# A change to a kernel

A Trainium2 kernel in raw Bass. Each change is traced through the code before it is run; then its result is given, and at the end why.

## The inputs

The reference program's inputs, by name, type and shape:

~~~text
x: float32 [32, 256, 256]
ctx_1024: float32 [32, 120, 256]
mask_S2_ik0: int32 [120]
L0_attn_Wq: float32 [256, 256]
L0_attn_bq: float32 [256]
L0_attn_Wk: float32 [256, 256]
L0_attn_bk: float32 [256]
L0_attn_Wv: float32 [256, 256]
L0_attn_bv: float32 [256]
L0_attn_Wo: float32 [256, 256]
L0_attn_bo: float32 [256]
L0_attn_Wq_lsr: float32 [16, 16, 32]
L0_attn_Wk_lsr: float32 [16, 16, 32]
L0_xattn_qkv_w: float32 [768, 256]
L0_xattn_proj_w: float32 [256, 256]
L0_xattn_proj_b: float32 [256]
L0_ffn_W_r: float32 [256, 256]
L0_ffn_W_k: float32 [256, 256]
L0_ffn_W_v: float32 [256, 256]
L0_ffn_mu_r: float32 [256]
L0_ffn_mu_k: float32 [256]
~~~

## The kernel

This version passes the check below. Parts that the changes do not touch are left out, as marked.

~~~python
from contextlib import ExitStack
import concourse.bass as bass
from concourse import mybir
F32 = mybir.dt.float32
F32R = mybir.dt.float32r
BF16 = mybir.dt.bfloat16
F16 = mybir.dt.float16
I32 = mybir.dt.int32
ALU = mybir.AluOpType
ACT = mybir.ActivationFunctionType
AX_X = mybir.AxisListType.X
P = 128
RING = 3
HEADS, DH, RANK = 16, 16, 32
EPS = 1e-5
MASKED = -1e30
LN2_12 = 8.317766166719343
XATTN_HEADS = 8
IN, SCORES, PROBS, CROSS, FFN = range(5)
LAST_SKEW = FFN
# ... lines 21 to 34 left out
def decoder_layer(nc, x, ctx_in, mask_in, Wq, bq, Wk, bk, Wv, bv, Wo, bo, Wq_lsr, Wk_lsr,
                  qkv_w, proj_w, proj_b, W_r, W_k, W_v, mu_r, mu_k, out):
    B, T, C = x.shape
    M = ctx_in.shape[1]
    NT, KC = T // P, C // P
    XSCALE = float(C // XATTN_HEADS) ** -0.5
    assert NT == 2 and KC == 2 and M <= P and C == HEADS * DH
    es = ExitStack()
    with es:
        def sb(name, shape, dt=F32):
            return es.enter_context(nc.sbuf_tensor(name, shape, dt))
        def ps(name, shape, dt=F32):
            return es.enter_context(nc.psum_tensor(name, shape, dt))
        def sem(name):
            return es.enter_context(nc.semaphore(name))
        ident = sb("ident", [P, P])
        identb = sb("identb", [P, P], BF16)
        mask_s = sb("mask_s", [P, 4, P], BF16)
        mask_t = sb("mask_t", [P, 4, P], BF16)
        ones_row = sb("ones_row", [1, P])
        neg_half = sb("neg_half", [P, NT])
# ... lines 56 to 61 stand in the diff
        turned_names = ["Wk", "Wv", "Wo", "Wxv", "Wp", "Wr", "Wkf", "Wvf"]
        SPLIT = ("Wq", "Wk", "Wv", "Wo", "Wr", "Wkf", "Wvf")
        wT = {n: sb("T_" + n, [P, KC, C]) for n in turned_names if n not in SPLIT}
        w_hi = {n: sb("hi_" + n, [P, KC, C], F32R) for n in SPLIT}
        w_lo = {n: sb("lo_" + n, [P, KC, C], F32R) for n in SPLIT}
        wx_fold = sb("wx_fold", [P, KC, C])
        cols = sb("cols", [P, 5, KC])
        BQ, BK, BV, MUR, MUK = range(5)
        bq_fold = sb("bq_fold", [P, KC])
        c1 = sb("c1", [P, C])
        pb_rep = sb("pb_rep", [P, C])
        mask_i = sb("mask_i", [M, 1], I32)
        keep = sb("keep", [M, 1])
        x_in = sb("x_in", [P, NT, C])
        xT = [[sb(f"xT_{part}{r}", [P, KC, T], F32R) for part in ("hi", "lo")] for r in range(RING)]
        parts = [sb(f"parts{s}", [P, KC, 2, T], F32R) for s in range(2)]
# ... lines 78 to 84 stand in the diff
        p_hi = [sb(f"p_hi{i}", [P, 1024], F16) for i in range(6)]
        p_lo = [sb(f"p_lo{i}", [P, 1024], F16) for i in range(6)]
        lsrT = p32[0][0:RANK, 0:512].rearrange("r (s a p) -> r s a p", s=2, a=KC)
        lsr_prod = p32[0][:, 512:768].rearrange("p (a b) -> p a b", a=KC)
        bv_rep = p32[0][:, 768:1024].rearrange("p (a b) -> p a b", a=KC)
        lsr = p32[1][:, 0:128].rearrange("p (s a r) -> p s a r", s=2, a=KC)
        block_diag = p32[1][:, 128:256]
        rows = p32[1][0:1, 256:768].rearrange("o (i c) -> o i c", i=2)
        raw = {n: t[:].bitcast(F32).rearrange("p (a c) -> p a c", a=KC) for n, t in zip(raw_names, p_hi + p_lo)}
        o_sum = sb("o_sum", [P, NT, HEADS // 2, DH + 1])
        o_rec = sb("o_rec", [P, NT, HEADS // 2])
        y = sb("y", [P, NT, HEADS, DH])
        yT = [sb("yT_" + part, [P, KC, T], F32R) for part in ("hi", "lo")]
# ... lines 98 to 103 left out
        sum2 = sb("sum2", [P, NT, C])
# ... lines 105 to 111 left out
        x1 = sum1
        x1p = sum1
        x1T = sb("x1T", [P, KC, T])
        s2_max = sb("s2_max", [P, NT])
        s2_neg = sb("s2_neg", [P, NT])
        s2_sum = sb("s2_sum", [P, NT])
        s2_rec = sb("s2_rec", [P, NT])
        a_exp = sb("a_exp", [P, NT, M])
# ... lines 120 to 134 stand in the diff
                       for r in range(RING)] for s in range(2)]
        ps_s = ps("ps_s", [P, 1024])
        ps_t = ps("ps_t", [P, 1024])
        ps_o = ps("ps_o", [P, NT, 512])
        ps_m = [ps(f"ps_m{i}", [P, 512]) for i in range(2)]
        setup_banks = [t for w in (ps_s, ps_t) for t in (w[:, 0:512], w[:, 512:1024])] + [ps_o[:, 0, :], ps_o[:, 1, :]]
        def sems(*names):
            return {n: sem(n) for n in names}
        filled = sems(*["f_" + n for n in ("xT", "q", "k", "v", "mT", "yT", "z1", "x1T", "s2", "g", "z2", "ctxT",
                                           "kx", "vx", "x2T", "k3", "r3", "v3")])
# ... lines 145 to 152 stand in the diff
        max_done = [sem(f"max_done{c}") for c in range(6)]
        p_hi_done = [sem(f"p_hi_done{c}") for c in range(6)]
# ... lines 155 to 167 stand in the diff
        offset_done = [sem(f"offset_done{i}") for i in range(3)]
        x_loaded = sem("x_loaded")
        parts_saved = [[sem(f"parts_saved{s}_{r}") for r in range(RING)] for s in range(2)]
        stack_loaded = [sem(f"stack_loaded{r}") for r in range(RING)]
        shift_loaded = [sem(f"shift_loaded{r}") for r in range(RING)]
        ctx_loaded = sem("ctx_loaded")
        x_res_loaded = sem("x_res_loaded")
        out_saved = sem("out_saved")
# ... lines 176 to 181 left out
        consts_ready = sem("consts_ready")
        consts_step = sem("consts_step")
        dve_consts = sem("dve_consts")
        ident_ready = sem("ident_ready")
        block_diag_ready = sem("block_diag_ready")
        v_zeroed = sem("v_zeroed")
        w_split = sem("w_split")
        setup_filled = sem("setup_filled")
        setup_taken = sem("setup_taken")
        def wait(eng, s, count):
# ... lines 192 to 200 stand in the diff
        ]
        WHERE = {u[0]: (bank, i) for bank in range(2) for i, u in enumerate(BANK_USERS[bank])}
        def bank_of(what):
            return ps_m[WHERE[what][0]]
        def bank_free(pe, what, turn, at):
            bank, i = WHERE[what]
            users = BANK_USERS[bank]
            for back in range(1, 3 * len(users)):
# ... lines 209 to 221 left out
        def column(c, h):
            width = P if c in NARROW else T
# ... lines 224 to 228 left out
        def flat(t):
            return t[:].rearrange("p a b -> p (a b)")
# ... lines 231 to 247 left out
        def _(sp):
# ... lines 249 to 252 left out
            def load_column(i, v, loaded):
                with nc.allow_non_contiguous_dma(reason="256 values to a column"):
                    sp.dma_start(cols[:, i, :], v.rearrange("(a p) -> p a", p=P)).then_inc(loaded, 16)
# ... lines 256 to 262 left out
            for i, v in ((BV, bv), (MUR, mu_r), (MUK, mu_k)):
# ... lines 264 to 272 left out
            def step(turn, at):
                if live(turn, at, IN) and not (isinstance(turn, int) and turn == at == 0):
                    load_x(Batch(turn, at, IN))
                at = at - 1
                b = Batch(turn, at, IN)
                if live(turn, at, PROBS):
                    c = Batch(turn, at, PROBS)
                    wait(sp, v_["sum1_done"], c.n)
                    sp.dma_start(x_res[:], tokens(x, c.n).rearrange("(j p) c -> p j c", p=P)).then_inc(x_res_loaded, 16)
                if live(turn, at, IN):
                    if b.static and b.n == 0:
                        sp.wait_ge(consts_ready, 1)
                    if not b.static or b.n >= 3:
                        before_it = Batch(turn, at - 3, IN)
                        sp.wait_ge(t_filled, before_it.chunks_done(T_ORDER, T_ORDER[-1]))
                    for s, ready, which in ((0, "q_lo", (0, 0, 1)), (1, "k_lo", (0, 1, 0))):
                        sp.wait_ge(v_[ready], b.n + 1)
# ... lines 290 to 298 left out
                if live(turn, at, SCORES):
                    c = Batch(turn, at, SCORES)
                    wait(sp, filled["f_ctxT"], c.n)
                    sp.dma_start(ctx_sb[:], tokens(ctx_in, c.n)).then_inc(ctx_loaded, 16)
                if live(turn, at, SCORES):
                    c = Batch(turn, at, SCORES)
                    sp.wait_ge(v_["shift_lo"], c.n + 1)
                    for g in range(2):
                        for part in range(2):
                            r0 = 64 * g + ONES_ROW + part
                            sp.dma_start(stack[0][c.slot][r0:r0 + 1].bitcast(F32),
                                         shift_parts[8 * g:8 * g + 8, part, :].bitcast(F32)).then_inc(shift_loaded[c.slot], 16)
                if live(turn, at, FFN):
                    c = Batch(turn, at, FFN)
# ... lines 313 to 318 left out
        def _(pe):
# ... lines 320 to 359 left out
            for a in range(KC):
                last = nc.tensor.matmul(bank[:, a:a + 1], lsr_prod[:, a, :], cols[:, BQ, a:a + 1], start=True, stop=True)
            last.then_inc(setup_filled, 1)
            pe.wait_ge(setup_taken, SETUP_FIRST)
            def other_weights():
# ... lines 365 to 376 left out
                pe.wait_ge(consts_ready, 1)
# ... lines 378 to 382 left out
                nc.tensor.matmul(bank[:, 0:C], ones_row[:], rows[:, 0, :], start=False, stop=True).then_inc(setup_filled, 1)
                bank = setup_bank()
                nc.tensor.matmul(bank[:, 0:C], ones_row[:], rows[:, 1, :], start=True, stop=True).then_inc(setup_filled, 1)
                assert bank_no[0] == SETUP_TOTAL
                pe.wait_ge(setup_taken, SETUP_TOTAL)
            def turn_tiles(bank, src):
                for k in range(KC):
                    for j in range(NT):
                        last = nc.tensor.transpose(bank[:, k * T + j * P:k * T + (j + 1) * P],
# ... lines 392 to 408 left out
            def rows_out_split(bank, w, src):
                for a in range(KC):
                    terms = [(ww[:, k, a * P:(a + 1) * P], ss[:, k, :]) for k in range(KC) for ww, ss in split_terms(w, src)]
                    for e, (ww, ss) in enumerate(terms):
                        last = nc.tensor.matmul(bank[:, a * T:(a + 1) * T], ww, ss, start=(e == 0),
# ... lines 414 to 422 left out
            def scores(b, c, target, free, free_count, done, left, right, mask):
# ... lines 424 to 426 left out
                width, col = (P, rows_at) if c in NARROW else (T, 0)
# ... lines 428 to 446 left out
                last.then_inc(done, 1)
            def step(turn, at):
                A, Sb, Pb, X, F = (Batch(turn, at, s) for s in range(5))
                on = [live(turn, at, s) for s in range(5)]
                def S(c):
                    if on[SCORES]:
                        if c == S_ORDER[0]:
                            pe.wait_ge(stack_loaded[Sb.slot], Sb.dma_count(12))
                        prev, count = before(S_ORDER, c, Sb)
                        scores(Sb, c, ps_s, max_done[prev], count, s_filled, stack[0], stack[1], mask_s)
                def Tr(c):
                    if on[PROBS]:
# ... lines 459 to 461 left out
                        scores(Pb, c, ps_t, exp_done[prev], count, t_filled, stack[1], stack[0], mask_t)
                def PV(half):
                    if not on[PROBS]:
# ... lines 465 to 467 left out
                    if half == 0:
                        pe.wait_ge(g_["v_lo"], b.n + 1)
# ... lines 470 to 486 left out
                if on[IN]:
                    bank = bank_free(pe, "xT", turn, at)
# ... lines 489 to 491 left out
                if on[CROSS]:
# ... lines 493 to 497 left out
                if on[IN]:
                    bank = bank_free(pe, "q", turn, at)
                    pe.wait_ge(v_["xT_lo"], A.n + 1)
                    rows_out_split(bank, "Wq", xT[A.slot]).then_inc(filled["f_q"], 1)
                Tr(2)
                if on[CROSS]:
                    bank = bank_free(pe, "z1", turn, at)
                    pe.wait_ge(v_["yT_lo"], X.n + 1)
# ... lines 506 to 508 left out
                if on[FFN]:
                    bank = bank_free(pe, "x2T", turn, at)
                    pe.wait_ge(a_["x2_ready"], F.n + 1)
                    turn_tiles(bank, x2).then_inc(filled["f_x2T"], 1)
                if on[IN]:
                    bank = bank_free(pe, "k", turn, at)
                    rows_out_split(bank, "Wk", xT[A.slot]).then_inc(filled["f_k"], 1)
                S(1)
                Tr(1)
                if on[CROSS]:
# ... lines 519 to 521 left out
                if on[SCORES]:
                    bank = bank_free(pe, "v", turn, at)
                    pe.wait_ge(v_["xT_lo"], Sb.n + 1)
                    tokens_out_split(bank, xT[Sb.slot], "Wv").then_inc(filled["f_v"], 1)
                S(4)
                Tr(4)
                if on[CROSS]:
                    bank = bank_free(pe, "s2", turn, at)
                    pe.wait_ge(a_["x1T_ready"], X.n + 1)
                    pe.wait_ge(a_["kxT_ready"], X.n + 1)
# ... lines 532 to 536 left out
                if on[FFN]:
                    bank = bank_free(pe, "k3", turn, at)
                    pe.wait_ge(v_["xk_lo"], F.n + 1)
                    rows_out_split(bank, "Wkf", xk).then_inc(filled["f_k3"], 1)
                S(5)
                Tr(5)
                if on[FFN]:
                    bank = bank_free(pe, "r3", turn, at)
                    pe.wait_ge(g_["xr_lo"], F.n + 1)
# ... lines 546 to 552 stand in the diff
                    last.then_inc(filled["f_g"], 1)
                if on[SCORES]:
                    bank = bank_free(pe, "mT", turn, at)
                    pe.wait_ge(max_done[5], Sb.n + 1)
                    for i in range(NT):
                        last = nc.tensor.transpose(bank[0:HEADS, i * P:(i + 1) * P],
                                                   row_max[:, i].rearrange("p g j -> p (g j)"), ident[:])
                    last.then_inc(filled["f_mT"], 1)
                PV(0)
                if on[PROBS]:
# ... lines 563 to 568 left out
                if on[FFN]:
                    bank = bank_free(pe, "v3", turn, at)
                    pe.wait_ge(v_["k_act_lo"], F.n + 1)
                    tokens_out_split(bank, k_act, "Wvf").then_inc(filled["f_v3"], 1)
                if on[CROSS]:
                    bank = bank_free(pe, "z2", turn, at)
                    pe.wait_ge(a_["g_ready"], X.n + 1)
                    pe.wait_ge(a_["vx_ready"], X.n + 1)
# ... lines 577 to 581 left out
                if on[PROBS]:
                    bank = bank_free(pe, "kx", turn, at)
                    pe.wait_ge(a_["ctxT_ready"], Pb.n + 1)
                    rows_out(bank, wx_fold, ctxT).then_inc(filled["f_kx"], 1)
                if on[PROBS]:
# ... lines 587 to 589 left out
        @block.scalar
        def _(act):
            def step(turn, at):
                A, Sb, Pb, X, F = (Batch(turn, at, s) for s in range(5))
                on = [live(turn, at, s) for s in range(5)]
                def exp(c):
                    if not on[PROBS]:
                        return
                    i = T_ORDER.index(c)
# ... lines 599 to 605 stand in the diff
                    if not prev.static or prev.n >= 0:
                        act.wait_ge(parts_saved[s][prev.slot], prev.dma_count(1))
                    bank = ps_m[WHERE[what][0]]
                    for a in range(KC):
# ... lines 610 to 615 stand in the diff
                        last = nc.scalar.activation(dst[:, j, :], src[:, j, :], ACT.Identity, bias=offset[i][:, j:j + 1],
                                                    scale=rstd[i][:, j:j + 1])
                    last.then_inc(a_[done], 1)
                def copy_high(c):
                    if on[PROBS]:
                        act.wait_ge(exp_done[c], Pb.n + 1)
                        wait(act, o_filled[1], Pb.n)
                        nc.scalar.copy(p_hi[c][:], p32[T_ORDER.index(c) % 3][:]).then_inc(p_hi_done[c], 1)
                if on[IN]:
                    act.wait_ge(filled["f_xT"], A.n + 1)
                    wait(act, filled["f_v"], A.n - 2)
                    nc.scalar.copy(flat(xT[A.slot][0]), bank_of("xT")[:]).then_inc(a_["xT_hi"], 1)
                if on[CROSS]:
                    act.wait_ge(filled["f_yT"], X.n + 1)
                    wait(act, filled["f_z1"], X.n)
                    nc.scalar.copy(flat(yT[0]), bank_of("yT")[:]).then_inc(a_["yT_hi"], 1)
                X1, F1 = Batch(turn, at - 1, CROSS), Batch(turn, at - 1, FFN)
                exp(0)
                if live(turn, at - 1, CROSS):
                    wait(act, v_["sum3_done"], X1.n)
                    normalise(1, X1, x2, sum2, "x2_ready")
                if on[IN]:
                    split_hi(A, 0, "q_hi", [bq_fold[:, a:a + 1] for a in range(KC)], "q")
                exp(2)
                if live(turn, at - 1, FFN):
                    act.wait_ge(offset_done[2], F1.n + 1)
                    for j in range(NT):
                        nc.scalar.activation(x3[:, j, :], sum3[:, j, :], ACT.Identity, bias=offset[2][:, j:j + 1],
# ... lines 644 to 652 stand in the diff
                if on[CROSS]:
                    wait(act, filled["f_x1T"], X.n)
                    normalise(0, X, x1, sum1, "x1_ready")
                exp(1)
                if on[FFN]:
                    act.wait_ge(v_["xk_ready"], F.n + 1)
                    wait(act, filled["f_k3"], F.n)
                    nc.scalar.copy(xk[0][:], xk_f32).then_inc(a_["xk_hi"], 1)
                if on[CROSS]:
                    act.wait_ge(filled["f_x1T"], X.n + 1)
                    wait(act, filled["f_s2"], X.n)
                    wait(act, v_["k_act_lo"], F.n)
                    nc.scalar.copy(flat(x1T), bank_of("x1T")[:]).then_inc(a_["x1T_ready"], 1)
                if on[SCORES]:
                    act.wait_ge(filled["f_v"], Sb.n + 1)
                    wait(act, o_filled[1], Sb.n - 2)
                    for j in range(NT):
                        last = nc.scalar.copy(v_parts[Sb.slot][:, j, :, 0, 0:DH],
                                              bank_of("v")[:, j * C:(j + 1) * C].rearrange("p (h d) -> p h d", h=HEADS))
                    last.then_inc(a_["v_hi"], 1)
                if on[FFN]:
                    act.wait_ge(v_["xr_ready"], F.n + 1)
                    wait(act, filled["f_r3"], F.n)
                    nc.scalar.copy(flat(xr[0]), flat(xr_f32)).then_inc(a_["xr_hi"], 1)
                exp(4)
# ... lines 678 to 684 stand in the diff
                    last.then_inc(a_["a_exp_done"], 1)
                if on[FFN]:
                    act.wait_ge(filled["f_k3"], F.n + 1)
                    wait(act, filled["f_v3"], F.n)
                    nc.scalar.activation(flat(k_act_f32), bank_of("k3")[:], ACT.Relu).then_inc(a_["k_relu_done"], 1)
                if on[FFN]:
                    act.wait_ge(a_["k_relu_done"], F.n + 1)
# ... lines 692 to 697 stand in the diff
                    nc.scalar.activation(flat(r_tanh), bank_of("r3")[:], ACT.Tanh, scale=0.5) \
                        .then_inc(a_["r_tanh_done"], 1)
                if on[FFN]:
                    act.wait_ge(a_["k_act_ready"], F.n + 1)
                    wait(act, filled["f_v3"], F.n)
                    nc.scalar.copy(flat(k_act[0]), flat(k_act_f32)).then_inc(a_["k_act_hi"], 1)
                if on[CROSS]:
                    act.wait_ge(filled["f_g"], X.n + 1)
                    wait(act, filled["f_z2"], X.n)
                    nc.scalar.activation(g_sb[:], bank_of("g")[0:M, 0:C], ACT.Copy, scale=keep[:]) \
                        .then_inc(a_["g_ready"], 1)
                copy_high(5)
                if on[SCORES]:
                    act.wait_ge(v_["v_rest_done"], Sb.n + 1)
                    for j in range(NT):
                        last = nc.scalar.copy(v_parts[Sb.slot][:, j, :, 1, 0:DH],
                                              v_rest[:, j, :].rearrange("p (h d) -> p h d", h=HEADS))
                    last.then_inc(a_["v_mid"], 1)
                if on[PROBS]:
                    act.wait_ge(filled["f_ctxT"], Pb.n + 1)
                    wait(act, filled["f_vx"], Pb.n)
                    nc.scalar.copy(flat(ctxT), bank_of("ctxT")[:, 0:KC * M]).then_inc(a_["ctxT_ready"], 1)
                    act.wait_ge(filled["f_kx"], Pb.n + 1)
                    wait(act, filled["f_s2"], Pb.n - 2)
                    nc.scalar.copy(flat(kxT[Pb.slot]), bank_of("kx")[:, 0:KC * M]).then_inc(a_["kxT_ready"], 1)
                if on[PROBS]:
                    act.wait_ge(filled["f_vx"], Pb.n + 1)
# ... lines 725 to 730 stand in the diff
            taken, splits = [0], [0]
            def setup_take():
                n = taken[0]
                dve.wait_ge(setup_filled, n + 1)
                taken[0] += 1
                return setup_banks[n % len(setup_banks)]
            def split_bank(n):
                bank = setup_take()
                nc.vector.tensor_copy(flat(w_hi[n]), bank).then_inc(w_split, 1)
                splits[0] += 1
                dve.wait_ge(w_split, splits[0])
                nc.vector.tensor_tensor(flat(w_lo[n]), bank, flat(w_hi[n]).bitcast(F32), ALU.subtract) \
                    .then_inc(setup_taken, 1)
            def copy_bank(dst):
                bank = setup_take()
                nc.vector.tensor_copy(dst, bank[:, 0:dst.shape[-1]]).then_inc(setup_taken, 1)
# ... lines 747 to 753 left out
            nc.vector.tensor_copy(p32[0][0:RANK, 0:512], bank[0:RANK, :]).then_inc(setup_taken, 1)
# ... lines 755 to 757 left out
            for a in range(KC):
                last = nc.vector.scalar_tensor_tensor(lsr_prod[:, a, :], bank[:, a * P:(a + 1) * P], float(RANK) ** -0.5,
                                                      block_diag, op0=ALU.mult, op1=ALU.mult)
            last.then_inc(setup_taken, 1)
            split_bank("Wq")
            copy_bank(bq_fold[:])
            assert taken[0] == SETUP_FIRST
            dve.wait_ge(setup_taken, SETUP_FIRST)
# ... lines 766 to 771 stand in the diff
                for n in turned_names[1:]:
                    if n in SPLIT:
                        split_bank(n)
                    else:
                        copy_bank(flat(wT[n]))
                copy_bank(flat(wx_fold))
                copy_bank(c1[:])
                copy_bank(pb_rep[:])
                assert taken[0] == SETUP_TOTAL
                dve.wait_ge(setup_taken, SETUP_TOTAL)
                dve.wait_ge(consts_ready, 1)
            def step(turn, at):
                A, Sb, Pb, X, F = (Batch(turn, at, s) for s in range(5))
                on = [live(turn, at, s) for s in range(5)]
                def row_maxima(c):
                    if not on[SCORES]:
                        return
                    dve.wait_ge(s_filled, Sb.chunks_done(S_ORDER, c))
                    if c == S_ORDER[0]:
                        wait(dve, filled["f_mT"], Sb.n)
# ... lines 792 to 797 left out
                def high_part(c):
                    if not on[PROBS]:
                        return
                    dve.wait_ge(exp_done[c], Pb.n + 1)
                    half = c if c in NARROW else (c - 2) // 2
                    wait(dve, o_filled[half], Pb.n)
                    nc.vector.tensor_copy(p_hi[c][:], p32[T_ORDER.index(c) % 3][:]).then_inc(p_hi_done[c], 1)
                def split_lo(b, s, hi, lo, bias, what):
                    dve.wait_ge(a_[hi], b.n + 1)
                    bank = ps_m[WHERE[what][0]]
                    for a in range(KC):
                        last = nc.vector.scalar_tensor_tensor(parts[s][:, a, 1, :], bank[:, a * T:(a + 1) * T], bias[a],
                                                              parts[s][:, a, 0, :].bitcast(F32),
                                                              op0=ALU.add, op1=ALU.subtract)
# ... lines 812 to 824 left out
                def attention_sums(half):
                    if not on[PROBS]:
# ... lines 827 to 830 left out
                    for i in range(NT):
                        nc.vector.tensor_reduce(o_sum[:, i],
                                                ps_o[:, i, 0:8 * 3 * (DH + 1)].rearrange("p (h a d) -> p h d a", h=8, a=3),
                                                AX_X, ALU.add).then_inc(o_summed[half], 1)
                    dve.wait_ge(o_summed[half], (b.n + 1) * 2)
                    nc.vector.reciprocal(o_rec[:], o_sum[:, :, :, DH]).then_inc(o_inverse[half], 1)
                def attention_out(half):
                    if not on[PROBS]:
                        return
                    b = Pb
                    dve.wait_ge(o_inverse[half], b.n + 1)
                    wait(dve, filled["f_yT"], b.n)
                    for i in range(NT):
# ... lines 844 to 853 stand in the diff
                    nc.vector.tensor_tensor(t[1][:], value[:], t[0][:].bitcast(F32), ALU.subtract).then_inc(v_[lo], 1)
                def turned_lo(b, what, dst, used):
                    dve.wait_ge(a_[what + "_hi"], b.n + 1)
                    wait(dve, *used)
                    nc.vector.tensor_tensor(flat(dst[1]), bank_of(what)[:], flat(dst[0]).bitcast(F32), ALU.subtract) \
                        .then_inc(v_[what + "_lo"], 1)
                if on[IN]:
                    turned_lo(A, "xT", xT[A.slot], (filled["f_v"], A.n - 2))
                row_maxima(0)
                if on[CROSS]:
                    turned_lo(X, "yT", yT, (filled["f_z1"], X.n))
                if live(turn, at - 1, FFN):
                    stats(2, Batch(turn, at - 1, FFN), sum3, v_["sum3_done"])
                high_part(0)
                row_maxima(2)
                if on[IN]:
                    split_lo(A, 0, "q_hi", "q_lo", [bq_fold[:, a:a + 1] for a in range(KC)], "q")
                if on[CROSS]:
                    dve.wait_ge(filled["f_z1"], X.n + 1)
                    dve.wait_ge(g_["x_c_ready"], X.n + 1)
                    wait(dve, a_["x1_ready"], X.n)
                    nc.vector.tensor_tensor(flat(sum1), bank_of("z1")[:], flat(x_res), ALU.add) \
                        .then_inc(v_["sum1_done"], 1)
                if on[CROSS]:
                    stats(0, X, sum1, v_["sum1_done"])
                row_maxima(3)
                high_part(2)
                high_part(3)
# ... lines 882 to 892 stand in the diff
                    wait(dve, g_["v_lo"], Sb.n)
                    for j in range(NT):
                        last = nc.vector.tensor_tensor(
                            v_rest[:, j, :].rearrange("p (h d) -> p h d", h=HEADS),
                            bank_of("v")[:, j * C:(j + 1) * C].rearrange("p (h d) -> p h d", h=HEADS),
                            v_parts[Sb.slot][:, j, :, 0, 0:DH], ALU.subtract)
                    last.then_inc(v_["v_rest_done"], 1)
                row_maxima(4)
                if on[CROSS]:
                    dve.wait_ge(filled["f_s2"], X.n + 1)
                    wait(dve, v_["s2_neg_done"], X.n)
                    nc.vector.tensor_reduce(s2_max[:], bank_of("s2")[:, 0:NT * M].rearrange("p (j m) -> p j m", j=NT),
                                            AX_X, ALU.max).then_inc(v_["s2_max_done"], 1)
                    dve.wait_ge(v_["s2_max_done"], X.n + 1)
                    wait(dve, a_["a_exp_done"], X.n)
                    nc.vector.tensor_scalar(s2_neg[:], s2_max[:], -XSCALE, None, ALU.mult) \
                        .then_inc(v_["s2_neg_done"], 1)
# ... lines 910 to 938 stand in the diff
                    dve.wait_ge(a_["r_tanh_done"], F.n + 1)
                    nc.vector.scalar_tensor_tensor(flat(gated), flat(r_tanh), 1.0, bank_of("v3")[:],
                                                   op0=ALU.add, op1=ALU.mult).then_inc(v_["gated_done"], 1)
                attention_out(0)
                if on[CROSS]:
                    dve.wait_ge(filled["f_z2"], X.n + 1)
                    dve.wait_ge(g_["x1p_ready"], X.n + 1)
                    wait(dve, a_["x2_ready"], X.n)
                    nc.vector.tensor_tensor(flat(sum2), bank_of("z2")[:], flat(x1p), ALU.add) \
                        .then_inc(v_["sum2_done"], 1)
                if on[FFN]:
                    dve.wait_ge(v_["gated_done"], F.n + 1)
                    wait(dve, out_saved, F.n * (16 * NT))
                    nc.vector.scalar_tensor_tensor(flat(sum3), flat(gated), 0.5, flat(x2),
                                                   op0=ALU.mult, op1=ALU.add).then_inc(v_["sum3_done"], 1)
                if on[CROSS]:
                    stats(1, X, sum2, v_["sum2_done"])
                attention_sums(1)
                attention_out(1)
            run_steps(dve, step, ahead=1, late=1, between=other_weights)
        @block.gpsimd
        def _(pool):
            done = [0]
            def link(ins):
                done[0] += 1
                ins.then_inc(consts_step, 1)
                pool.wait_ge(consts_step, done[0])
            g = nc.gpsimd
            link(g.memset(ident[:], 0.0))
            g.affine_select(out=ident[:], in_=ident[:], compare_op=ALU.not_equal, fill=1.0, base=0,
                            pattern=[[-1, P]], channel_multiplier=1).then_inc(ident_ready, 1)
            pool.wait_ge(ident_ready, 1)
            link(g.memset(block_diag, 1.0))
            bd = block_diag.rearrange("p (g e) -> p g e", e=DH)
            link(g.affine_select(out=bd, in_=bd, compare_op=ALU.is_ge, fill=0.0, base=0,
# ... lines 974 to 980 stand in the diff
                    link(g.memset(stack[1][r][64 * h + 32:64 * h + 64].bitcast(F32), 1.0))
            link(g.tensor_copy(identb[:], ident[:]))
            link(g.memset(mask_s[:], 0.0))
            link(g.memset(mask_t[:], 0.0))
            link(g.affine_select(out=mask_s[:], in_=mask_s[:], compare_op=ALU.is_ge, fill=MASKED, base=0,
# ... lines 986 to 992 stand in the diff
                i = T_ORDER.index(c)
                g.tensor_tensor(p_lo[c][:], p32[i % 3][:], p_hi[c][:], ALU.subtract).then_inc(p_lo_done[c], 1)
            def inverse_deviation(i, b):
                pool.wait_ge(mv_done[i], b.n + 1)
                wait(pool, (a_["x1_ready"], a_["x2_ready"], x3_ready[1])[i], b.n)
                g.tensor_tensor(var[i][:], mv[i][:, :, 1], eps[:], ALU.add).then_inc(var_done[i], 1)
                g.tensor_tensor(neg_mean[i][:], mv[i][:, :, 0], minus_one[:], ALU.mult).then_inc(neg_mean_done[i], 1)
                pool.wait_ge(var_done[i], b.n + 1)
                g.tensor_tensor(rstd[i][:], var[i][:], neg_half[:], ALU.pow).then_inc(rstd_done[i], 1)
                pool.wait_ge(neg_mean_done[i], b.n + 1)
                pool.wait_ge(rstd_done[i], b.n + 1)
                g.tensor_tensor(offset[i][:], neg_mean[i][:], rstd[i][:], ALU.mult).then_inc(offset_done[i], 1)
            def step(turn, at):
                A, Sb, Pb, X, F = (Batch(turn, at, s) for s in range(5))
                on = [live(turn, at, s) for s in range(5)]
                if on[CROSS]:
                    pool.wait_ge(x_res_loaded, (X.n + 1) * 16)
                    g.tensor_tensor(x_res[:], x_res[:], c1[:].unsqueeze(1).to_broadcast([P, NT, C]), ALU.add) \
                        .then_inc(g_["x_c_ready"], 1)
                if live(turn, at - 1, FFN):
                    inverse_deviation(2, Batch(turn, at - 1, FFN))
                if on[PROBS]:
# ... lines 1015 to 1025 stand in the diff
                if on[FFN]:
                    pool.wait_ge(a_["xr_hi"], F.n + 1)
                    g.tensor_tensor(xr[1][:], xr_f32[:], xr[0][:].bitcast(F32), ALU.subtract) \
                        .then_inc(g_["xr_lo"], 1)
                if on[CROSS]:
                    pool.wait_ge(a_["x1_ready"], X.n + 1)
                    pool.wait_ge(filled["f_x1T"], X.n + 1)
                    g.tensor_tensor(x1p[:], x1[:], pb_rep[:].unsqueeze(1).to_broadcast([P, NT, C]), ALU.add) \
                        .then_inc(g_["x1p_ready"], 1)
                if on[PROBS]:
# ... lines 1036 to 1038 left out
                if on[SCORES]:
                    pool.wait_ge(a_["v_mid"], Sb.n + 1)
                    for j in range(NT):
                        last = g.tensor_tensor(v_parts[Sb.slot][:, j, :, 2, 0:DH],
                                               v_rest[:, j, :].rearrange("p (h d) -> p h d", h=HEADS),
                                               v_parts[Sb.slot][:, j, :, 1, 0:DH], ALU.subtract)
                    last.then_inc(g_["v_lo"], 1)
                if on[CROSS]:
# ... lines 1047 to 1069 left out
~~~

## The check

Each version is built for the chip and then run in the instruction-level simulator with its race detector on. The run must end, and the outputs must be finite and agree with the reference within bounds. A version can fail by a data race, a semaphore race, a deadlock, NaN or inf, wrong values, a read of memory that it has not written, or a refusal by the build. The simulator fills memory that was never written with NaN and refuses most reads of bytes that still belong to an earlier tile.

## Change 1, to the kernel above

~~~diff
--- before.py
+++ after.py
@@ -56,6 +56,7 @@
         eps = sb("eps", [P, NT])
         minus_one = sb("minus_one", [P, NT])
         pause = sb("pause", [P, 1])
+        ln_scale = sb("ln_scale", [P, 1])
         raw_names = ["Wk", "Wq", "Wv", "Wo", "Wxv", "Wp", "Wr", "Wkf", "Wvf", "Wxq", "Wxk"]
         raw_dram = {"Wq": Wq, "Wk": Wk, "Wv": Wv, "Wo": Wo, "Wxq": qkv_w[0:C, :], "Wxk": qkv_w[C:2 * C, :],
                     "Wxv": qkv_w[2 * C:3 * C, :], "Wp": proj_w, "Wr": W_r, "Wkf": W_k, "Wvf": W_v}
@@ -78,7 +79,6 @@
         stack = [[sb(f"stack{s}_{r}", [P, HEADS // 2, T], F32R) for r in range(RING)] for s in range(2)]
         row_max = sb("row_max", [P, NT, 2, HEADS // 2])
         shift_parts = sb("shift_parts", [HEADS, 2, T], F32R)
-        shift = shift_parts[:, 1, :].bitcast(F32)
         v_parts = [sb(f"v_parts{r}", [P, NT, HEADS, 3, DH + 1], BF16) for r in range(RING)]
         v_rest = sb("v_rest", [P, NT, C])
         p32 = [sb(f"p32_{i}", [P, 1024]) for i in range(3)]
@@ -120,15 +120,16 @@
         a_nrm = sb("a_nrm", [P, NT, M])
         g_sb = sb("g_sb", [M, C])
         x2 = sb("x2", [P, NT, C])
-        x2T = sb("x2T", [P, KC, 1 + T])
-        dx = sb("dx", [P, KC, T])
+        u_k = sb("u_k", [P, KC, T])
+        u_r = sb("u_r", [P, KC, T])
+        other = sb("other", [P, 2, KC])
         xr = [sb("xr_" + part, [P, KC, T], F32R) for part in ("hi", "lo")]
         xk = [sb("xk_" + part, [P, KC, T], F32R) for part in ("hi", "lo")]
         k_act = [sb("k_act_" + part, [P, KC, T], F32R) for part in ("hi", "lo")]
         r_tanh = sb("r_tanh", [P, NT, C])
         gated = r_tanh
         xk_f32 = r_tanh[:].rearrange("p a b -> p (a b)").rearrange("p (a b) -> p a b", a=KC)
-        xr_f32 = dx
+        xr_f32 = u_r
         k_act_f32 = x1T
         x3 = sum3
         parts_dram = [[nc.dram_tensor(f"parts_dram{s}_{r}", [KC * P, 2, T], F32, kind="Internal").ap()
@@ -145,8 +146,8 @@
         s_filled, t_filled = sem("s_filled"), sem("t_filled")
         o_filled = [sem(f"o_filled{c}") for c in range(2)]
         exp_done = [sem(f"exp_done{c}") for c in range(6)]
-        a_ = sems("xT_hi", "q_hi", "k_hi", "v_hi", "v_mid", "yT_hi", "x1T_ready", "a_exp_done", "g_ready",
-                  "vx_ready", "x2T_ready", "k_relu_done", "r_tanh_done", "k_act_ready", "xk_hi", "xr_hi", "k_act_hi",
+        a_ = sems("xT_hi", "q_hi", "k_hi", "v_hi", "v_mid", "yT_hi", "x1T_ready", "a_exp_done", "a_ready", "g_ready", "uk_ready", "ur_ready",
+                  "vx_ready", "k_relu_done", "r_tanh_done", "k_act_ready", "xk_hi", "xr_hi", "k_act_hi",
                   "ctxT_ready", "kxT_ready",
                   "x1_ready", "x2_ready")
         x3_ready = [sem(f"x3_ready{j}") for j in range(NT)]
@@ -155,13 +156,13 @@
         o_summed = [sem(f"o_summed{c}") for c in range(2)]
         o_inverse = [sem(f"o_inverse{c}") for c in range(2)]
         y_ready = [sem(f"y_ready{c}") for c in range(2)]
-        v_ = sems("xT_lo", "yT_lo", "q_lo", "k_lo", "v_rest_done", "shift_done", "shift_hi", "shift_lo",
-                  "s2_max_done", "s2_neg_done", "s2_rec_done", "a_ready", "sum1_done", "sum2_done", "sum3_done",
+        v_ = sems("xT_lo", "yT_lo", "q_lo", "k_lo", "v_rest_done", "shift_hi", "shift_lo",
+                  "s2_max_done", "s2_neg_done", "s2_rec_done", "sum1_done", "sum2_done", "sum3_done",
                   "gated_done", "xr_ready", "xk_ready", "xk_lo", "k_act_lo")
         bn_done = [sem(f"bn_done{i}") for i in range(3)]
         mv_done = [sem(f"mv_done{i}") for i in range(3)]
         p_lo_done = [sem(f"p_lo_done{c}") for c in range(6)]
-        g_ = sems("x_c_ready", "x1p_ready", "v_lo", "dx_done", "xr_lo")
+        g_ = sems("x_c_ready", "x1p_ready", "v_lo", "xr_lo")
         var_done = [sem(f"var_done{i}") for i in range(3)]
         rstd_done = [sem(f"rstd_done{i}") for i in range(3)]
         neg_mean_done = [sem(f"neg_mean_done{i}") for i in range(3)]
@@ -192,9 +193,9 @@
             if not isinstance(count, int) or count > 0:
                 eng.wait_ge(s, count)
         BANK_USERS = [
-            [("xT", IN, v_["xT_lo"]), ("z1", CROSS, v_["sum1_done"]), ("x2T", FFN, a_["x2T_ready"]),
+            [("xT", IN, v_["xT_lo"]), ("z1", CROSS, v_["sum1_done"]), ("x2T", FFN, v_["xr_ready"]),
              ("x1T", CROSS, a_["x1T_ready"]), ("s2", CROSS, a_["a_exp_done"]), ("r3", FFN, a_["r_tanh_done"]),
-             ("mT", SCORES, v_["shift_done"]), ("v3", FFN, v_["gated_done"]), ("kx", PROBS, a_["kxT_ready"])],
+             ("mT", SCORES, v_["shift_lo"]), ("v3", FFN, v_["gated_done"]), ("kx", PROBS, a_["kxT_ready"])],
             [("yT", CROSS, v_["yT_lo"]), ("q", IN, v_["q_lo"]), ("k", IN, v_["k_lo"]),
              ("v", SCORES, v_["v_rest_done"]), ("k3", FFN, a_["k_relu_done"]), ("g", CROSS, a_["g_ready"]),
              ("ctxT", PROBS, a_["ctxT_ready"]), ("z2", CROSS, v_["sum2_done"]), ("vx", PROBS, a_["vx_ready"])],
@@ -546,7 +547,7 @@
                     tokens_out_split(bank, xr, "Wr").then_inc(filled["f_r3"], 1)
                 if on[CROSS]:
                     bank = bank_free(pe, "g", turn, at)
-                    pe.wait_ge(v_["a_ready"], X.n + 1)
+                    pe.wait_ge(a_["a_ready"], X.n + 1)
                     for k in range(KC):
                         last = nc.tensor.matmul(bank[0:M, 0:C], a_nrm[:, k, :], wT["Wp"][:, k, :],
                                                 start=(k == 0), stop=(k == KC - 1))
@@ -599,7 +600,7 @@
                     act.wait_ge(t_filled, Pb.chunks_done(T_ORDER, c))
                     prev, count = (T_ORDER[i - 3], Pb.n + 1) if i >= 3 else (T_ORDER[i + 3], Pb.n)
                     wait(act, p_lo_done[prev], count)
-                    nc.scalar.activation(p32[i % 3][:], ps_t[:], ACT.Exp).then_inc(exp_done[c], 1)
+                    nc.scalar.activation(p32[i % 3][:], ps_t[:], ACT.Exp, bias=ln_scale[:]).then_inc(exp_done[c], 1)
                 def split_hi(b, s, name, bias, what):
                     act.wait_ge(filled["f_" + what], b.n + 1)
                     prev = Batch(turn, at - 1, IN)
@@ -610,6 +611,11 @@
                         last = nc.scalar.activation(parts[s][:, a, 0, :], bank[:, a * T:(a + 1) * T], ACT.Identity,
                                                     bias=bias[a])
                     last.then_inc(a_[name], 1)
+                def before_it(i, dst, done):
+                    for k in range(KC):
+                        last = nc.scalar.activation(dst[:, k, 1:T], bank_of("x2T")[:, k * T:k * T + T - 1], ACT.Copy,
+                                                    scale=other[:, i, k:k + 1])
+                    last.then_inc(a_[done], 1)
                 def normalise(i, b, dst, src, done):
                     act.wait_ge(offset_done[i], b.n + 1)
                     for j in range(NT):
@@ -644,9 +650,10 @@
                                              scale=rstd[2][:, j:j + 1]).then_inc(x3_ready[j], 1)
                 if on[FFN]:
                     act.wait_ge(filled["f_x2T"], F.n + 1)
-                    wait(act, v_["xr_ready"], F.n)
-                    nc.scalar.copy(x2T[:, :, 1:1 + T], bank_of("x2T")[:].rearrange("p (a b) -> p a b", a=KC)) \
-                        .then_inc(a_["x2T_ready"], 1)
+                    wait(act, v_["xk_ready"], F.n)
+                    before_it(0, u_k, "uk_ready")
+                    wait(act, g_["xr_lo"], F.n)
+                    before_it(1, u_r, "ur_ready")
                 exp(3)
                 if on[IN]:
                     split_hi(A, 1, "k_hi", [cols[:, BK, a:a + 1] for a in range(KC)], "k")
@@ -678,7 +685,7 @@
                 copy_high(4)
                 if on[CROSS]:
                     act.wait_ge(v_["s2_neg_done"], X.n + 1)
-                    wait(act, v_["a_ready"], X.n)
+                    wait(act, a_["a_ready"], X.n)
                     for j in range(NT):
                         last = nc.scalar.activation(a_exp[:, j, :], bank_of("s2")[:, j * M:(j + 1) * M], ACT.Exp,
                                                     bias=s2_neg[:, j:j + 1], scale=XSCALE, accum_out=s2_sum[:, j:j + 1])
@@ -692,6 +699,12 @@
                     nc.scalar.activation(flat(k_act_f32), flat(k_act_f32), ACT.Square) \
                         .then_inc(a_["k_act_ready"], 1)
                 exp(5)
+                if on[CROSS]:
+                    act.wait_ge(v_["s2_rec_done"], X.n + 1)
+                    wait(act, filled["f_g"], X.n)
+                    for j in range(NT):
+                        last = nc.scalar.activation(a_nrm[:, j, :], a_exp[:, j, :], ACT.Copy, scale=s2_rec[:, j:j + 1])
+                    last.then_inc(a_["a_ready"], 1)
                 if on[FFN]:
                     act.wait_ge(filled["f_r3"], F.n + 1)
                     wait(act, v_["sum3_done"], F.n)
@@ -725,6 +738,7 @@
                     wait(act, filled["f_z2"], Pb.n - 2)
                     nc.scalar.copy(vx[Pb.slot][:], bank_of("vx")[0:M, 0:C]).then_inc(a_["vx_ready"], 1)
             act.wait_ge(setup_taken, SETUP_FIRST)
+            act.wait_ge(consts_ready, 1)
             run_steps(act, step, ahead=1)
         @block.vector
         def _(dve):
@@ -766,6 +780,8 @@
             def other_weights():
                 dve.wait_ge(small_loaded, 16 * 6)
                 nc.vector.tensor_scalar(keep[:], mask_i[:], 0.0, None, ALU.not_equal)
+                nc.vector.tensor_scalar(other[:, 0, :], cols[:, MUK, :], -1.0, 1.0, ALU.mult, ALU.add)
+                nc.vector.tensor_scalar(other[:, 1, :], cols[:, MUR, :], -1.0, 1.0, ALU.mult, ALU.add)
                 for a in range(KC):
                     last = nc.vector.tensor_scalar(bv_rep[:, a, :], ident[:], 0.0, cols[:, BV, a:a + 1], ALU.mult, ALU.add)
                 last.then_inc(dve_consts, 1)
@@ -844,10 +860,10 @@
                         last = nc.vector.tensor_tensor(y[:, i, 8 * half:8 * half + 8, :], o_sum[:, i, :, 0:DH],
                                                        o_rec[:, i, :].unsqueeze(2).to_broadcast([P, 8, DH]), ALU.mult)
                     last.then_inc(y_ready[half], 1)
-                def mix(dst, mu, ready):
+                def mix(dst, mu, u, ready):
                     for k in range(KC):
-                        last = nc.vector.scalar_tensor_tensor(dst[:, k, :], dx[:, k, :], cols[:, mu, k:k + 1],
-                                                              x2T[:, k, 0:T], op0=ALU.mult, op1=ALU.add)
+                        last = nc.vector.scalar_tensor_tensor(dst[:, k, :], bank_of("x2T")[:, k * T:(k + 1) * T],
+                                                              cols[:, mu, k:k + 1], u[:, k, :], op0=ALU.mult, op1=ALU.add)
                     last.then_inc(v_[ready], 1)
                 def low_of(value, t, hi, lo):
                     dve.wait_ge(a_[hi], F.n + 1)
@@ -882,11 +898,13 @@
                 if on[IN]:
                     split_lo(A, 1, "k_hi", "k_lo", [cols[:, BK, a:a + 1] for a in range(KC)], "k")
                 if on[FFN]:
-                    dve.wait_ge(g_["dx_done"], F.n + 1)
-                    mix(xk_f32, MUK, "xk_ready")
+                    dve.wait_ge(a_["uk_ready"], F.n + 1)
+                    wait(dve, v_["sum3_done"], F.n)
+                    mix(xk_f32, MUK, u_k, "xk_ready")
                 row_maxima(1)
                 if on[FFN]:
-                    mix(xr_f32, MUR, "xr_ready")
+                    dve.wait_ge(a_["ur_ready"], F.n + 1)
+                    mix(xr_f32, MUR, u_r, "xr_ready")
                     low_of(xk_f32, xk, "xk_hi", "xk_lo")
                 if on[SCORES]:
                     dve.wait_ge(a_["v_hi"], Sb.n + 1)
@@ -910,29 +928,23 @@
                 high_part(1)
                 if on[CROSS]:
                     dve.wait_ge(a_["a_exp_done"], X.n + 1)
-                    wait(dve, v_["a_ready"], X.n)
+                    wait(dve, a_["a_ready"], X.n)
                     nc.vector.reciprocal(s2_rec[:], s2_sum[:]).then_inc(v_["s2_rec_done"], 1)
-                    dve.wait_ge(v_["s2_rec_done"], X.n + 1)
-                    wait(dve, filled["f_g"], X.n)
-                    for j in range(NT):
-                        last = nc.vector.tensor_scalar(a_nrm[:, j, :], a_exp[:, j, :], s2_rec[:, j:j + 1], None, ALU.mult)
-                    last.then_inc(v_["a_ready"], 1)
                 row_maxima(5)
                 if on[SCORES]:
                     dve.wait_ge(filled["f_mT"], Sb.n + 1)
                     prev = Batch(turn, at - 1, SCORES)
                     if not prev.static or prev.n >= 0:
                         dve.wait_ge(shift_loaded[prev.slot], prev.dma_count(4))
-                    nc.vector.tensor_scalar(shift, bank_of("mT")[0:HEADS, 0:T], -1.0, LN2_12, ALU.mult, ALU.add) \
-                        .then_inc(v_["shift_done"], 1)
+                    nc.vector.tensor_scalar(shift_parts[:, 0, :], bank_of("mT")[0:HEADS, 0:T], -1.0, None, ALU.mult) \
+                        .then_inc(v_["shift_hi"], 1)
                 if on[FFN]:
                     low_of(k_act_f32, k_act, "k_act_hi", "k_act_lo")
                 if on[SCORES]:
-                    dve.wait_ge(v_["shift_done"], Sb.n + 1)
-                    nc.vector.tensor_copy(shift_parts[:, 0, :], shift).then_inc(v_["shift_hi"], 1)
                     dve.wait_ge(v_["shift_hi"], Sb.n + 1)
-                    nc.vector.tensor_tensor(shift_parts[:, 1, :], shift, shift_parts[:, 0, :].bitcast(F32),
-                                            ALU.subtract).then_inc(v_["shift_lo"], 1)
+                    nc.vector.scalar_tensor_tensor(shift_parts[:, 1, :], bank_of("mT")[0:HEADS, 0:T], -1.0,
+                                                   shift_parts[:, 0, :].bitcast(F32), op0=ALU.mult,
+                                                   op1=ALU.subtract).then_inc(v_["shift_lo"], 1)
                 attention_sums(0)
                 if on[FFN]:
                     dve.wait_ge(filled["f_v3"], F.n + 1)
@@ -974,7 +986,7 @@
                                  pattern=[[-DH, P // DH], [0, DH]], channel_multiplier=1))
             g.affine_select(out=bd, in_=bd, compare_op=ALU.is_ge, fill=0.0, base=DH - 1,
                             pattern=[[DH, P // DH], [0, DH]], channel_multiplier=-1).then_inc(block_diag_ready, 1)
-            for t, value in ((ones_row, 1.0), (neg_half, -0.5), (eps, EPS), (minus_one, -1.0)):
+            for t, value in ((ones_row, 1.0), (neg_half, -0.5), (eps, EPS), (minus_one, -1.0), (ln_scale, LN2_12)):
                 link(g.memset(t[:], value))
             for r in range(RING):
                 for h in range(2):
@@ -986,7 +998,8 @@
                                  pattern=[[0, 4], [-1, P]], channel_multiplier=1))
             link(g.affine_select(out=mask_t[:], in_=mask_t[:], compare_op=ALU.is_ge, fill=MASKED, base=0,
                                  pattern=[[0, 4], [1, P]], channel_multiplier=-1))
-            g.memset(x2T[:, :, 0:1], 0.0).then_inc(consts_ready, 1)
+            link(g.memset(u_r[:, :, 0:1], 0.0))
+            g.memset(u_k[:, :, 0:1], 0.0).then_inc(consts_ready, 1)
             pool.wait_ge(setup_taken, SETUP_TOTAL)
             def low_part(c, b):
                 pool.wait_ge(p_hi_done[c], b.n + 1)
@@ -1015,11 +1028,6 @@
                     low_part(0, Pb)
                 if on[CROSS]:
                     inverse_deviation(0, X)
-                if on[FFN]:
-                    pool.wait_ge(a_["x2T_ready"], F.n + 1)
-                    wait(pool, v_["xr_ready"], F.n)
-                    g.tensor_tensor(dx[:], x2T[:, :, 1:1 + T], x2T[:, :, 0:T], ALU.subtract) \
-                        .then_inc(g_["dx_done"], 1)
                 if on[PROBS]:
                     low_part(2, Pb)
                     low_part(3, Pb)
~~~

### Trace

1. The diff, hunk by hunk.
   - `ln_scale` [P,1] is new in SBUF.
   - The alias `shift` is removed.
   - `x2T` and `dx` are replaced by `u_k`, `u_r` [P,KC,T] and `other` [P,2,KC]; `xr_f32` now names `u_r`.
   - Semaphores: `x2T_ready`, `shift_done` and `dx_done` go, `uk_ready` and `ur_ready` come, and `a_ready` moves from `v_` to `a_`.
   - `BANK_USERS`: "x2T" is freed by `xr_ready`, "mT" by `shift_lo`.
   - PE "g" waits on `a_["a_ready"]`.
   - The `p32` Exp takes `bias=ln_scale`.
   - ACT `before_it` fills columns 1..T-1 of `u_k` and `u_r` from bank 0.
   - ACT now computes `a_nrm` after `exp(5)`.
   - ACT waits for `consts_ready` once.
   - DVE writes `other`; `mix` reads bank 0 and `u`.
   - DVE loses `a_nrm`, and the shift split takes two instructions instead of three.
   - Pool sets `ln_scale` and column 0 of `u_r` and `u_k`; its `dx` block goes.

2. Space and semaphore count. `x2T` took 2*257*4 = 2056 bytes and `dx` 2048. The new tiles take 2048 + 2048 + 16 + 4, so growth is a few bytes plus padding. Semaphores change by +2 in `a_`, -2 in `v_` and -1 in `g_`. Neither grows materially.

3. Constants. Does ACT read `ln_scale` before it is written? Pool's `link(g.memset(t[:], value))` precedes the `consts_ready` increment, and ACT has `act.wait_ge(consts_ready, 1)` before its steps. Pool reaches that increment before its wait on `setup_taken` for SETUP_TOTAL, so the new ACT wait adds no cycle. `other` is written by DVE after `small_loaded` reaches 16*6, ahead of the `dve_consts` increment. Its first reader follows `f_x2T`, which follows DVE's steps that come after `other_weights`. The column-load lines are left out in part; `cols[:, BV]` has its reader behind the same wait.

4. Shift. Formerly the split value was -max + LN2_12; now it is -max, and Exp adds LN2_12 per partition. ScalarE applies the bias before the function, so the exponent is the same. The high part is written to F32R `shift_parts[:, 0, :]`, and the low part is `bank * -1.0 - high` after `dve.wait_ge(v_["shift_hi"], Sb.n + 1)`. The overwrite is guarded by `shift_loaded` of the previous batch. The last bank read is the `shift_lo` instruction, which is the semaphore now named for "mT". The intervening `low_of(k_act_f32, ...)` waits on `k_act_hi`, whose chain runs through k3, relu and square and needs no mT. This closes.

5. Attention normalisation on ACT. `act.wait_ge(v_["s2_rec_done"], X.n + 1)` covers `s2_rec`, and `wait(act, filled["f_g"], X.n)` protects `a_nrm` from overwriting. `a_exp` is written and read on ACT; its writer's completion reaches ACT through `a_exp_done`, DVE's wait and `s2_rec_done`. DVE's next reciprocal waits on `a_["a_ready"]`, and the PE "g" matmul waits for the same. Is there a cycle? ACT's `exp(5)` needs `Tr(5)`, which PE issues before "g"; DVE's reciprocal comes before `row_maxima(5)` and `S(5)` is also before "g". No edge leads back from "g" to these.

6. `u_k`. ACT writes columns 1..255 with (1-mu)*x2[t-1]; the read `k*T : k*T+T-1` is 255 elements, which matches `dst[:, k, 1:T]`. DVE adds mu*x2[t] over 256 columns, equal to the former mixture. The destination is `xk_f32`, an alias of `r_tanh`, so column 0 of `u_k` stays at Pool's 0.0. Overwriting `u_k` waits on `xk_ready`; overwriting `r_tanh` follows `wait(dve, v_["sum3_done"], F.n)`. This closes.

7. Bank 0, "x2T". The bank is freed at `xr_ready`, DVE's last read. Can ACT's second `before_it` overlap DVE's first `mix`? DVE waits for `uk_ready` only, while ACT goes on to `before_it(1, u_r, "ur_ready")` on the same bank. With IN on, DVE's `split_lo(A, 1, "k_hi", ...)` waits for `k_hi`, which ACT produces after both `before_it` calls, and ScalarE's queue is strict FIFO. With PROBS on, `high_part(3)` waits for `exp_done[3]`, also later on ACT. In the last two drain steps with FFN on, both are off, so nothing separates the two reads. The Trainium skill's PSUM page counts reads against reads on one bank and quadrant as a collision. No byte is written by either party, so it is not an ordinary memory race; whether the detector flags a pair of reads is not shown. It stands as a possible fault.

8. `u_r`. Which instruction gives column 0 its zero for each batch? Pool does it once: `link(g.memset(u_r[:, :, 0:1], 0.0))`. ACT's `before_it` writes `dst[:, k, 1:T]` only. But `xr_f32 = u_r`, and DVE runs `mix(xr_f32, MUR, u_r, "xr_ready")`, so destination and addend are the same tile, column 0 included.
   - Batch 0: u_r[0] = 0, and after `mix` u_r[0] = mu*x2_0[0]. This is right for batch 0.
   - Batch 1: ACT refills 1..255; column 0 still holds mu*x2_0[0]. After `mix` it is mu*(x2_0[0] + x2_1[0]); the right value is mu*x2_1[0].
   - Batch n: column 0 holds mu times the sum of the first tokens of batches 0 to n.

   Does any later writer clear it? The readers are ACT's copy into `xr[0]` and Pool's subtraction into `xr[1]`; neither writes `u_r`. The old `dx` was rewritten whole for each batch and the zero lay in `x2T`, which ACT wrote only at columns 1..T. Left-out lines are unchanged by the diff and cannot name `u_r`; `xr_f32` is used at its printed places only.

9. Effect of step 8. Both `xr` parts carry the bad column into the "Wr" matmul, then `r_tanh`, `gated`, `sum3` and the output row of token 0 in every batch from the second. x2 is a normalised value of order one, so the extra term is as large as the proper one. Nothing becomes NaN. The code's three-slot ring and its runtime turns imply more than one batch.

10. Order around `u_r`. The refill waits on `wait(act, g_["xr_lo"], F.n)`, Pool's last read, and ACT's own `xr_hi` read precedes that. DVE's `mix` waits on `ur_ready`. Access order is sound, so step 8 is a matter of value alone.

11. Weighing. The stale column 0 of `u_r` is certain on every schedule from batch 1 onward and shows at the comparison. The overlapping reads of bank 0 in the drain steps could be reported earlier if read pairs count in the simulator, but that is only possible. The run is expected to finish with finite outputs whose first token per later batch disagrees with the reference.

Verdict before the run: it gives wrong values (chance of passing: 4 in 100).

### Result

The version failed with a data race.

~~~text
PsumBankConflict: PSUM bank conflict (core 0): DVE READ(ps_m0) and the earlier Activation READ(ps_m0) both use PSUM bank 6, partitions 0-31, and nothing orders them: the earlier instruction is Activation instruction #1346 and engine DVE is only synchronized with Activation instructions through #1344.
Prior Instruction I-4250 : ACT Activation out=[dt.float32@u_r_set+257:[[512, 128], [1, 255]]] in=[dt.float32@ps_m0_set+256:[[512, 128], [1, 255]], 0, dt.float32@other_set+3:[[4, 128], [1, 1]], 0] func=ActivationFunctionType.Copy  update:S[ur_ready]++1
Current Instruction I-5763 : DVE TensorScalarPtr wait:S[sum3_done]>=30 out=[dt.float32@r_tanh_set:[[512, 128], [1, 256]]] in=[dt.float32@ps_m0_set:[[512, 128], [1, 256]], dt.float32@cols_set+8:[[10, 128], [1, 1]], dt.float32@u_k_set:[[512, 128], [1, 256]]] op0=AluOpType.mult reverse0=False op1=AluOpType.add reverse1=False apply_transpose=False is_tensor_scalar_addr=False is_scalar_tensor_tensor=True is_tensor_tensor_scan=False negate_second_output=False 
~~~

## Trying a fix

Step 7 found the collision: Activation #1346, the read of ps_m0_set+256 that updates ur_ready, meets DVE's first mix read into r_tanh, which waited only for uk_ready and sum3_done>=30; DVE is synchronized through #1344. Step 8's stale column 0 of u_r also needs mending, since mix writes it in place.

~~~diff
--- before.py
+++ after.py
@@ -863,6 +863,8 @@
                 def mix(dst, mu, u, ready):
                     for k in range(KC):
-                        last = nc.vector.scalar_tensor_tensor(dst[:, k, :], bank_of("x2T")[:, k * T:(k + 1) * T],
-                                                              cols[:, mu, k:k + 1], u[:, k, :], op0=ALU.mult, op1=ALU.add)
+                        nc.vector.tensor_scalar(dst[:, k, 0:1], bank_of("x2T")[:, k * T:k * T + 1],
+                                                cols[:, mu, k:k + 1], None, ALU.mult)
+                        last = nc.vector.scalar_tensor_tensor(dst[:, k, 1:T], bank_of("x2T")[:, k * T + 1:(k + 1) * T],
+                                                              cols[:, mu, k:k + 1], u[:, k, 1:T], op0=ALU.mult, op1=ALU.add)
                     last.then_inc(v_[ready], 1)
                 def low_of(value, t, hi, lo):
@@ -900,9 +902,9 @@
                 if on[FFN]:
                     dve.wait_ge(a_["uk_ready"], F.n + 1)
+                    dve.wait_ge(a_["ur_ready"], F.n + 1)
                     wait(dve, v_["sum3_done"], F.n)
                     mix(xk_f32, MUK, u_k, "xk_ready")
                 row_maxima(1)
                 if on[FFN]:
-                    dve.wait_ge(a_["ur_ready"], F.n + 1)
                     mix(xr_f32, MUR, u_r, "xr_ready")
                     low_of(xk_f32, xk, "xk_hi", "xk_lo")
~~~

With the wait for ur_ready moved before the first mix, every ACT read of ps_m0 for x2T ends before DVE's first one. ACT reaches ur_ready without needing this batch's mix, so no cycle appears. Column 0 becomes mu times the bank value and no longer reads u, so nothing carries over between batches; the two writes are disjoint and the last one signals. No tile or semaphore is added. The remaining risk is another race that the first report hid. Chance of passing: 88 in 100.

The patched version passed the check.

The run confirms that the two edits together pass the check; the patched version was not run on a chip. The patch cures both faults: the moved wait orders ACT's reads before DVE's, and column 0 is computed without `u`. The overlap of `before_it(1, ...)` with the first `mix` that it removes was possible only in the last two drain steps with FFN on, and it is the reported fault; with IN or PROBS on, the waits that step 7 names already order the two. Neither hunk was run alone. Another place would be a zeroing of column 0 of `u_r` for each batch.

## Why change 1 failed

The deciding rule is in the message: ScalarE and VectorE reads of one bank and quadrant conflict when nothing orders them; by the Trainium skill's page on PSUM, they collide on a chip when they overlap in time. By that page, such a collision on a chip ends the run with error 1004, and the colliding readers mostly get wrong data. The failing version was not run on a chip.

The kernel before the change read the "x2T" bank only in ACT's copy; DVE read `x2T` in SBUF.

The trace in hindsight. Step 7 found the exact pair and the drain steps, then left it as "a possible fault" because "whether the detector flags a pair of reads is not shown". The page that step 7 cites counts reads against reads as a collision, so the doubt should have been settled toward a fault. The missing order was printed: DVE waits on `uk_ready` while ACT's next two activations read the same bank.

Step 11 called only the value fault certain, and its expectation that the run would finish and fail at the comparison was false. The absent ordering follows from the code as well, and it is met while the program runs, before any output is compared.

Step 8's second fault follows from the code, but its wrong values were not seen in a run, since the conflict stopped the version first.

To carry over. When one engine's PSUM copy is replaced by reads of the bank from two engines, check that each pair of accesses from different engines to the same bank and quadrant is ordered, reads against reads included. Repeat the check in drain steps, where waits of switched-off stages no longer supply the order. When a buffer becomes an alias of an in-place result, check that a constant set once in it survives each batch.
